# A change to a kernel

A Trainium2 kernel in raw Bass. Each change is traced through the code before it is run; then its result is given, and at the end why.

## The inputs

From the reference program:

~~~python
kernel_name = 'mk_conv_seq_d2_conv_nchw256_8c8d96'
~~~

The reference program's inputs, by name, type and shape:

~~~text
x: float32 [4, 256, 64, 64]
L0_conv_w1: float32 [128, 256, 7, 7]
L0_conv_b1: float32 [128]
L0_conv_w2: float32 [49, 128, 1, 1]
L0_conv_b2: float32 [49]
L1_conv_w1: float32 [64, 256, 1, 1]
L1_conv_g1: float32 [64]
L1_conv_b1: float32 [64]
L1_conv_w2: float32 [64, 64, 3, 3]
L1_conv_g2: float32 [64]
L1_conv_b2: float32 [64]
L1_conv_w3: float32 [256, 64, 1, 1]
L1_conv_g3: float32 [256]
L1_conv_b3: float32 [256]
~~~

## The kernel

This version passes the check below. Parts that the changes do not touch are left out, as marked.

~~~python
from contextlib import ExitStack
import numpy as np
import concourse.bass as bass
from concourse import mybir
F32 = mybir.dt.float32
F32R = mybir.dt.float32r
ALU = mybir.AluOpType
ACT = mybir.ActivationFunctionType
AX_X = mybir.AxisListType.X
P = 128
B, C, H, W = 4, 256, 64, 64
CB = C // P
K = 7
KK = K * K
KP = KK + 1
MID0 = 128
SH, SW = H // 2, W // 2
SPX = SH * SW
HALF = SPX // 2
HR = SH // 2
PAD = K // 2
NT = SH // 4
MID1 = 64
STEPS = 4 * B
EPS = 1e-5
H2_DVE = 2
# ... lines 27 to 50 stand in the diff
TSTRIDE = PXB + 4
PXSTRIDE = 2 * NT * TSTRIDE - 4
BANDS = P * (PXSTRIDE + 4)
WIN = 10
def window(h, t):
    return max(4 * t - PAD, HR * h), min(4 * t + 4 + PAD, HR * h + HR)
TILES = [[t for t in range(NT) if window(h, t)[0] < window(h, t)[1]] for h in range(2)]
# ... lines 58 to 71 stand in the diff
    y1_dram = nc.dram_tensor("y1_dram", (STEPS, MID1, SPX), F32, kind="Internal").ap()
    top = ExitStack()
    with top:
        def sem(name):
            return top.enter_context(nc.semaphore(name))
        def sb(stack, name, shape, dt=F32):
            return stack.enter_context(nc.sbuf_tensor(name, shape, dt))
        ps = top.enter_context(nc.psum_tensor("ps", [P, 8, 512], F32))
        psR = [ps[:, 0, :], ps[:, 1, :]]
        psX = [ps[:, 3, :], ps[:, 4, :]]
# ... lines 82 to 85 left out
        bn = sb(top, "bn", [P, 8])
        l0 = ExitStack()
# ... lines 88 to 97 stand in the diff
        wide = sb(l0r, "wide", [P, 4, 4, K * SW])
        up = sb(l0r, "up", [P, 4, 3 * KP])
# ... lines 100 to 111 stand in the diff
        b1bc = sb(l0a, "b1bc", [P, P])
        ones = sb(l0a, "ones", [1, P])
        b2row = sb(l0a, "b2row", [1, KP])
# ... lines 115 to 125 left out
        logit = sb(l0b, "logit", [P, 4, BANK])
        me = sb(l0b, "me", [P, BANK])
        mo = sb(l0b, "mo", [P, BANK])
        probs = sb(l0b, "probs", [P, 4, 4, KK])
# ... lines 130 to 155 left out
        zeroed, consts, masked = sem("zeroed"), sem("consts"), sem("masked")
        small_loaded, bn_loaded, w1_loaded = sem("small_loaded"), sem("bn_loaded"), [sem("w1_loaded0"), sem("w1_loaded1")]
        bands_zero, edge_done = sem("bands_zero"), sem("edge_done")
# ... lines 159 to 167 stand in the diff
        scattered, raw_loaded = sem("scattered"), [sem("raw_loaded0"), sem("raw_loaded1")]
        bt_done, band_hi_done, band_lo_done = sem("bt_done"), sem("band_hi_done"), sem("band_lo_done")
        xq_loaded = [sem("xq_loaded0"), sem("xq_loaded1")]
        xt_done, xT_hi_done, xT_lo_done = sem("xt_done"), sem("xT_hi_done"), sem("xT_lo_done")
# ... lines 172 to 186 left out
        def schedule(q):
# ... lines 188 to 191 left out
            coming = q - LAG + 1 if 0 <= q - LAG + 1 < STEPS else None
            soft = q // 2 - 1 if q % 2 == 0 and 0 <= q // 2 - 1 < PAIRS else None
            return conv, first, image, tail, coming, soft
        def positions(flat, off, step):
            return bass.AP(tensor=flat.tensor, offset=flat.offset + off,
# ... lines 197 to 207 stand in the diff
            return COMBOS * s + i + 1
        def last_unit(t):
            return max(i for i, (h, tt) in enumerate(UNITS) if tt == t)
# ... lines 211 to 234 left out
        def v2_of(rows, ty):
            at = (ty % 2) * 3 * MID1
            return psR[ty // 2][rows, at:at + 3 * MID1].rearrange("p (t m) -> p t m", m=MID1)
        def v2_blocks(v):
            even, odd = slice(0, MID1), slice(MID1, P)
            return [(v[even, 0:3, even], 1), (v[even, 0:3, odd], 0), (v[even, 3:6, odd], 2),
# ... lines 241 to 251 stand in the diff
            sp.dma_start(b2row[:, 0:KK], b2.rearrange("(a k) -> a k", a=1)).then_inc(small_loaded, 16)
            for kb in range(CB):
                sp.dma_start(w1raw[:, kb, :, :].rearrange("p c t -> p (c t)"),
# ... lines 255 to 262 stand in the diff
            cut = P * 16 * K * SW
            sp.dma_start(bands[0:cut].rearrange("(p e) -> p e", p=P), zeros).then_inc(bands_zero, 16)
# ... lines 265 to 273 left out
            def load_xq(g, pt):
# ... lines 275 to 278 left out
                else:
                    sp.wait_ge(chunk_done, 1)
                n, a = g // 4, (g // 2) % 2
                for cb in range(CB):
# ... lines 283 to 293 stand in the diff
                    if s:
                        sp.wait_ge(raw_loaded[h], 16 * 2 * s)
                n = (K - 1) * SW + K
                for row in range(4):
                    dst = bass.AP(tensor=bands.tensor, offset=32 * row * PXSTRIDE + (row + 1) * SW - PAD,
# ... lines 299 to 312 left out
                             x1[:, :, :]).then_inc(x1_stored[h], 16)
# ... lines 314 to 323 stand in the diff
                sp.dma_start(y[64 * a:64 * a + 64, 2 * n + b, :], y1_dram[i]).then_inc(y_loaded[last], 16)
            def half(q):
                conv, first, image, tail, coming, soft = schedule(q)
# ... lines 327 to 347 stand in the diff
                if image is not None:
# ... lines 349 to 357 stand in the diff
                sp.wait_ge(comb_done, COMBOS * PAIRS)
# ... lines 359 to 361 left out
            def load_ys():
                for i in range(STEPS - LAG):
# ... lines 364 to 371 stand in the diff
                sp.wait_ge(x1_stored[h], 16 * STEPS)
# ... lines 373 to 386 left out
        def _(pool):
            for t in (ident[:, :], gavg[:, :], up[:, :, :], dn[:, :, :], w2T[:, KK:KP], b2row[:, KK:KP]):
                pool.memset(t, 0.0).then_inc(consts, 1)
# ... lines 390 to 397 stand in the diff
                if i:
                    pool.wait_ge(masked, i)
                pool.affine_select(out=t, in_=t, compare_op=ALU.not_equal, fill=value, base=off, pattern=[[-1, P]],
# ... lines 401 to 458 stand in the diff
                pool.memset(t[:, :, :].bitcast(F32), 0.0).then_inc(corners, 1)
            for t in (h1_hi, h1_lo):
                for e in (0, SH):
# ... lines 462 to 469 left out
        def _(act):
            def copy(dst, src):
                return act.activation(dst, src, ACT.Copy)
            act.wait_ge(prep_pe, 3)
            for kb in range(CB):
# ... lines 475 to 509 stand in the diff
                    act.wait_ge(y_done, 2 * g + 1)
                elif g:
# ... lines 512 to 520 left out
            def xT(g, pt):
                act.wait_ge(xt_done, 4 * g + pt + 1)
                wait_slot(act, g, 2 * pt + 1)
                copy(xT_hi[:, 2 * pt % 4:2 * pt % 4 + 2, :], psXT.rearrange("p (t c) -> p t c", c=C)).then_inc(xT_hi_done, 1)
            def bandhi(g, t):
                act.wait_ge(bt_done, NT * g + t + 1)
                wait_slot(act, g, t)
                lo, hi = band_cols(t)
                copy(by_fours(band_hi[:, t % 4, band_rows(t), :]), window_of(psB[:, lo:hi])).then_inc(band_hi_done, 1)
            def yhalf(g, h):
# ... lines 531 to 533 left out
                copy(y1[:, h, :], psU[MID1:P, :]).then_inc(yhalf_done, 1)
            def exponentials(s):
                act.wait_ge(sub_done, s + 1)
                act.activation(probs[:, :, :, :], probs[:, :, :, :], ACT.Exp).then_inc(exp_done, 1)
# ... lines 538 to 564 stand in the diff
                act.wait_ge(vt_done, 2)
# ... lines 566 to 613 left out
        def _(pe):
            def mm3(dst, l_hi, l_lo, r_hi_, r_lo_, first, last, **kw):
                pe.matmul(dst, l_hi, r_hi_, start=first, stop=False, **kw)
                pe.matmul(dst, l_hi, r_lo_, start=False, stop=False, **kw)
                return pe.matmul(dst, l_lo, r_hi_, start=False, stop=last, **kw)
# ... lines 619 to 626 left out
            pe.matmul(psB[:, 0:KP], ones[:, :], b2row[:, :], start=False, stop=True).then_inc(prep_pe, 1)
            for i in range(CB * K):
                kb, v = divmod(i, K)
# ... lines 630 to 664 stand in the diff
            def band_T(g, t):
# ... lines 666 to 676 left out
            def x_T(g, pt):
                pe.wait_ge(xq_loaded[pt % 2], 64 * g + 32 * (pt // 2 + 1))
                if g or pt:
                    pe.wait_ge(xT_lo_done, 4 * g + pt)
                for t in range(2):
                    for kb in range(CB):
                        mm = pe.transpose(psXT[:, t * C + kb * P:t * C + (kb + 1) * P],
                                          xq[:, pt % 2, kb, 4 * t:4 * t + 4, g % 2::2], ident[:, :])
                mm.then_inc(xt_done, 1)
# ... lines 686 to 702 left out
            def proj(g, h):
                pe.wait_ge(x1_lo_done, 4 * g + 2 * h + 2)
                if g or h:
                    pe.wait_ge(y1_done, 2 * g + h)
                for cb in range(CB):
                    for j, r in enumerate((x1_hi, x1_lo)):
                        mm = pe.matmul(psU, v1pack[:, cb, :], r[:, cb, :],
                                       start=(cb == 0 and j == 0), stop=(cb == CB - 1 and j == 1))
# ... lines 711 to 740 stand in the diff
                for k in range(2):
                    for t in range(6 - 3 * k):
                        mm = pe.transpose(psR[k][:, t * MID1:(t + 1) * MID1], v2raw[:, :, 6 * k + t::9],
# ... lines 744 to 798 left out
        def _(dve):
            def minus(dst, a, b):
                return dve.tensor_tensor(dst, a, b, ALU.subtract)
# ... lines 802 to 820 left out
            dve.tensor_copy(w2T[:, 0:KK], psU[:, 0:KK]).then_inc(prep_dve, 1)
            dve.wait_ge(v1_hi_done, 2)
            for kb in range(CB):
                minus(v1pack[:, kb, MID1:P], psXT[:, kb * MID1:(kb + 1) * MID1],
# ... lines 825 to 873 stand in the diff
                for i, (t, r0) in enumerate(((up, 4), (dn, 3))):
                    part = logit[:, :, r0 * KP:(r0 + 3) * KP]
# ... lines 876 to 882 left out
                dve.tensor_reduce(m, lg, AX_X, ALU.max).then_inc(max_done, 1)
                dve.wait_ge(max_done, s + 1)
                minus(probs[:, :, :, :], lg, m.unsqueeze(3).to_broadcast([P, 4, 4, KK])).then_inc(sub_done, 1)
# ... lines 886 to 897 stand in the diff
                    dve.wait_ge(scattered, 64 * s)
                dve.tensor_tensor(wide.rearrange("p w r (u c) -> p w (r u) c", c=SW)[:, :, :, 0:K], p, inside[:, :, :].unsqueeze(2).to_broadcast([P, 4, 4 * K, K]), ALU.mult).then_inc(probs_done, 1)
# ... lines 900 to 903 left out
            def xT(g, pt):
                slots = slice(2 * pt % 4, 2 * pt % 4 + 2)
                dve.wait_ge(xT_hi_done, 4 * g + pt + 1)
                wait_slot(dve, g, 2 * pt + 1)
                minus(xT_lo[:, slots, :], psXT.rearrange("p (t c) -> p t c", c=C), xT_hi[:, slots, :].bitcast(F32)
                      ).then_inc(xT_lo_done, 1)
            def bandlo(g, t):
                dve.wait_ge(band_hi_done, NT * g + t + 1)
                wait_slot(dve, g, t)
                lo, hi = band_cols(t)
                minus(by_fours(band_lo[:, t % 4, band_rows(t), :]), window_of(psB[:, lo:hi]),
                      by_fours(band_hi[:, t % 4, band_rows(t), :].bitcast(F32))).then_inc(band_lo_done, 1)
# ... lines 916 to 920 left out
            def half(q):
# ... lines 922 to 934 stand in the diff
                    if c == 0 and image is not None:
                        xT(image, 0)
                    if c == 1 and soft is not None:
                        softmax_top(soft)
                    if c == 1 and tail is not None:
                        y_out(tail, 1)
                    if c == 2 and image is not None:
# ... lines 942 to 955 stand in the diff
                    rows = slice(64 * a, 64 * a + 64)
# ... lines 957 to 1042 left out
~~~

## The check

Each version is built for the chip and then run in the instruction-level simulator with its race detector on. The run must end, and the outputs must be finite and agree with the reference within bounds. A version can fail by a data race, a semaphore race, a deadlock, NaN or inf, wrong values, a read of memory that it has not written, or a refusal by the build. The simulator fills memory that was never written with NaN and refuses most reads of bytes that still belong to an earlier tile. The race detector takes semaphore waits and drains, with what follows from them, as order. Queue order serves between TensorE's matmuls and transposes, except in the row-tile case below; on another engine it does not order a compute instruction's write after an earlier compute instruction's read, whatever the distance. It also counts as data races, when nothing orders them, two engines on one PSUM bank and 32-partition quadrant, reads included; two matmuls from different row tiles of one tiling mode into one bank and quadrant; and two Pool instructions in which different Q7 cores both read or both write the same 16 partitions, the cores being counted from each operand's start partition. A wait on an engine's compute instruction covers its earlier compute instructions. Most reads of SBUF or PSUM bytes last written under another tensor's name are refused, padding included.

## Change 1, to the kernel above

~~~diff
--- before.py
+++ after.py
@@ -27,24 +27,34 @@
 X1_SLOTS = 6
 PAIRS = 2 * B
 XC = W + 2 * PAD + 2
-XLEN = SH * XC + 8
+XLEN = SH * XC + 6
 NF = K * KP
 BANK = 10 * KP
 JN = SW // 4 + 1
 SIG = 4 * JN * 16
-NW = 15
-MAIN, EVEN, ODD = 0, 1, 2
-MID, EV, OD = 0, 1, 2
-TAPS = {(MAIN, MID): (10, 11), (MAIN, EV): (7, 9), (MAIN, OD): (8, 6),
-        (EVEN, MID): (12, 13), (EVEN, EV): (0, 4), (EVEN, OD): (2, 6),
-        (ODD, MID): (14, 5), (ODD, EV): (1, 5), (ODD, OD): (3,)}
-SUMS = [(7, 0, 1), (12, 0, 2), (8, 2, 3), (14, 1, 3), (10, 7, 8), (9, 4, 5), (13, 4, 6), (11, 9, 6)]
-SUM_AFTER = [1, 2, 3, 3, 3, 5, 6, 6]
-LAST_USE = [1, 3, 2, 3, 6, 5, 7]
-CHUNKS = 18
+TWO, ONE, MINUS, HALF1, MHALF, ZERO, INF = range(7)
+TAPS = {TWO: (0, 1), ONE: (2, 3), MINUS: (4, 5), HALF1: (6, 7), MHALF: (8, 9), ZERO: (10, 11), INF: (12,)}
+NW = 13
+DIRECT = {0: 10, 3: 12, 4: 11}
+PART, WHOLE = 0, 1
+SUMS = {3: [(PART, 0, 4.0, 2, 0), (PART, 1, 4.0, 3, 1), (WHOLE, 0, 2.0, 1, 0),
+            (PART, 0, 1.0, 2, 0), (PART, 1, 1.0, 3, 1), (WHOLE, 2, 1.0, 1, 0), (WHOLE, 4, -1.0, 1, 0),
+            (PART, 0, 0.25, 2, 0), (PART, 1, 0.25, 3, 1), (WHOLE, 6, 0.5, 1, 0), (WHOLE, 8, -0.5, 1, 0)],
+        6: [(PART, 0, 4.0, 6, 4), (WHOLE, 1, 2.0, None, 0),
+            (PART, 0, 1.0, 6, 4), (WHOLE, 3, 1.0, None, 0), (WHOLE, 5, -1.0, None, 0),
+            (PART, 0, 0.25, 6, 4), (WHOLE, 7, 0.5, None, 0), (WHOLE, 9, -0.5, None, 0)]}
+WHOLES = [t[1] for v in (3, 6) for t in SUMS[v] if t[0] == WHOLE]
+MADE = {3: len(SUMS[3]), 6: len(SUMS[3]) + len(SUMS[6])}
+WHOLE_AT = [n + 1 for n, t in enumerate(SUMS[3] + SUMS[6]) if t[0] == WHOLE]
+ORDER = [(TWO, 0), (ONE, 0), (MINUS, 0), (TWO, 1), (ONE, 1), (MINUS, 1), (HALF1, 0), (MHALF, 0), (HALF1, 1), (MHALF, 1),
+         (ZERO, 0), (INF, 0), (ZERO, 1), (INF, 1)]
+BANKS = {TWO: 0, ONE: 1, MINUS: 2, HALF1: 1, MHALF: 0, ZERO: 2, INF: 1}
+CHUNKS = len(ORDER)
 NCHUNK = PAIRS * CHUNKS
 RING = 5
-SLOTS = 9
+XBUFS = 3
+TBUFS = 2
+SLOTS = CHUNKS // 2
 LAG = 3
 HALVES = 2 * PAIRS + LAG + 1
 PXB = 12 * SW
@@ -58,14 +68,14 @@
 UNITS = [(h, t) for h in range(2) for t in TILES[h]]
 def chunk_of(k):
     s, c = divmod(k, CHUNKS)
-    return s, c // 6, (c // 3) % 2, c % 3
-def has_source(k):
-    _, sig, _, part = chunk_of(k)
-    return not (sig == MAIN and part == MID)
-def sources(k):
-    return sum(has_source(i) for i in range(k + 1))
-COMBOS = 12
-(ME_MID, ME_BIAS, MO_OD, ME_EV, L0_MID, L1_MID, L0_EV, L1_OD, L2_MID, L3_MID, L2_EV, L3_OD) = range(COMBOS)
+    return s, ORDER[c][0], ORDER[c][1]
+def chunk_at(s, point, cb):
+    return CHUNKS * s + ORDER.index((point, cb))
+BY_POOL = (ONE, MINUS)
+def signals(k):
+    mine = chunk_of(k)[1] in BY_POOL
+    return sum((chunk_of(i)[1] in BY_POOL) == mine for i in range(k + 1))
+(C_ONE, C_BIAS, C_SUM, C_DIFF, C_TWO), C_HALF, C_MHALF, C_ZERO, C_INF, COMBOS = range(5), 8, 12, 16, 17, 18
 def build(nc, x, w1, b1, w2, b2, v1, g1, c1, v2, g2, c2, v3, g3, c3, out):
     bands = nc.dram_tensor("bands", (BANDS,), F32, kind="Internal").ap()
     x1_dram = nc.dram_tensor("x1_dram", (STEPS, CB, P, SPX), F32, kind="Internal").ap()
@@ -88,10 +98,9 @@
         w_hi = sb(l0, "w_hi", [P, CB, NW, NF], F32R)
         w_lo = sb(l0, "w_lo", [P, CB, NW, NF], F32R)
         ring = sb(l0, "ring", [P, RING, 2, SIG], F32R)
-        diff_e = sb(l0, "diff_e", [P, SIG])
-        diff_o = sb(l0, "diff_o", [P, SIG])
-        base = sb(l0, "base", [P, 2 * (SH * XC // 4 + 1)])
-        xraw = sb(l0, "xraw", [P, CB, XLEN])
+        xbuf = sb(l0, "xbuf", [P, XBUFS, XLEN])
+        pairs2 = sb(l0, "pairs2", [P, 4 * 8 * JN * 4])
+        whole = sb(l0, "whole", [P, TBUFS, SIG])
         l0r = ExitStack()
         v1pack = sb(l0r, "v1pack", [P, CB, P], F32R)
         bias = sb(l0r, "bias", [P, KP])
@@ -100,12 +109,13 @@
         dn = sb(l0r, "dn", [P, 4, 3 * KP])
         edge = sb(l0r, "edge", [P, 8])
         inside = sb(l0r, "inside", [P, 4, K])
-        smx = sb(l0r, "smx", [P, 3, 16])
+        smx = sb(l0r, "smx", [P, 2, 16])
         w2T = sb(l0r, "w2T", [P, KP])
         l0a = ExitStack()
         w1raw = sb(l0a, "w1raw", [P, CB, P, KK])
         wf = sb(l0a, "wf", [P, K, NF])
-        wsum = sb(l0a, "wsum", [P, 4, NF])
+        wpart = sb(l0a, "wpart", [P, 2, NF])
+        wsum = sb(l0a, "wsum", [P, 3, NF])
         w2raw = sb(l0a, "w2raw", [KK, P])
         v1raw = sb(l0a, "v1raw", [MID1, C])
         b1s = sb(l0a, "b1s", [P, 1])
@@ -159,9 +169,11 @@
         prep_pe, prep_dve = sem("prep_pe"), sem("prep_dve")
         weff_done, whi_done, wf_done, wlo_done = sem("weff_done"), sem("whi_done"), sem("wf_done"), sem("wlo_done")
         v1_hi_done, v1_lo_done = sem("v1_hi_done"), sem("v1_lo_done")
-        wsum_done, wsum_hi_done, wsum_lo_done = sem("wsum_done"), sem("wsum_hi_done"), sem("wsum_lo_done")
-        x_loaded = [sem("x_loaded0"), sem("x_loaded1")]
-        source_done, sig_hi_done, sig_lo_done, chunk_done = sem("source_done"), sem("sig_hi_done"), sem("sig_lo_done"), sem("chunk_done")
+        wmade, wsum_hi_done, wsum_lo_done = sem("wmade"), sem("wsum_hi_done"), sem("wsum_lo_done")
+        x_loaded = [sem(f"x_loaded{i}") for i in range(XBUFS)]
+        pads_done, a_done, b_done, c_done = sem("pads_done"), sem("a_done"), sem("b_done"), sem("c_done")
+        sig_dve, sig_pool, sig_step = sem("sig_dve"), sem("sig_pool"), sem("sig_step")
+        sig_hi_done, sig_lo_done, chunk_done = sem("sig_hi_done"), sem("sig_lo_done"), sem("chunk_done")
         comb_done, spilled, add_done = sem("comb_done"), sem("spilled"), sem("add_done")
         max_done, sub_done, exp_done = sem("max_done"), sem("sub_done"), sem("exp_done")
         norm_done, probs_done = sem("norm_done"), sem("probs_done")
@@ -197,11 +209,12 @@
                            ap=[list(flat.ap[0]), [step, 4 * JN], [4 * JN * step, 8], [1, 2]])
         def packed(flat):
             return flat.rearrange("p (m g b) -> p m g b", g=8, b=2)
-        def signal(k):
-            _, sig, cb, part = chunk_of(k)
-            if part == MID:
-                return positions(xraw[:, cb, :], 6, 8) if sig == MAIN else positions(base[:, :], 2, 4)
-            return packed((diff_e if part == EV else diff_o)[:, :])
+        def every_fourth(flat, t):
+            return flat[:, 2 * t:2 * t + 8 * SH * JN - 6].rearrange("p (m b) -> p m b", b=2)[:, ::4, :]
+        def xflat(i):
+            return xbuf[:, i % XBUFS, :]
+        def made(eng, k):
+            eng.wait_ge(sig_pool if chunk_of(k)[1] in BY_POOL else sig_dve, signals(k))
         def split(k, i):
             return packed(ring[:, k % RING, i, :])
         def comb(s, i):
@@ -241,11 +254,16 @@
                     (v[odd, 0:3, even], 0), (v[odd, 3:6, even], 2), (v[odd, 3:6, odd], 1)]
         @block.sync
         def _(sp):
-            def load_x(s, cb):
-                n, a = s // 2, s % 2
+            def load_x(i):
+                if i >= 2 * PAIRS:
+                    return
+                n, a, cb = i // 4, (i // 2) % 2, i % 2
+                if i >= XBUFS:
+                    k = chunk_at((i - XBUFS) // 2, INF, (i - XBUFS) % 2)
+                    sp.wait_ge(sig_dve, signals(k))
                 src = x[n, cb * P:(cb + 1) * P].rearrange("p (r a) w -> p r a w", a=2)[:, :, a, :]
-                sp.dma_start(xraw[:, cb, 0:SH * XC].rearrange("p (r c) -> p r c", c=XC)[:, :, 2 * PAD:2 * PAD + W], src
-                             ).then_inc(x_loaded[cb], 16)
+                sp.dma_start(xflat(i)[:, 0:SH * XC].rearrange("p (r c) -> p r c", c=XC)[:, :, 2 * PAD:2 * PAD + W], src
+                             ).then_inc(x_loaded[i % XBUFS], 16)
             sp.dma_start(w2raw[:, :], w2.rearrange("k o a b -> k (o a b)")).then_inc(small_loaded, 16)
             sp.dma_start(v1raw[:, :], v1.rearrange("m c a b -> m (c a b)")).then_inc(small_loaded, 16)
             sp.dma_start(b1s[:, :], b1.rearrange("(p a) -> p a", a=1)).then_inc(small_loaded, 16)
@@ -255,8 +273,9 @@
                              w1[:, kb * P:(kb + 1) * P, :, :].rearrange("o c u v -> o (c u v)")
                              ).then_inc(w1_loaded[kb], 16)
                 if kb == 0:
-                    for cb in range(CB):
-                        load_x(0, cb)
+                    for i in range(CB):
+                        load_x(i)
+            load_x(2)
             sp.wait_ge(zeroed, 1)
             total = BANDS
             zeros = wide.rearrange("p w r e -> p (w r e)")
@@ -283,11 +302,12 @@
                     src = x[n, cb * P:(cb + 1) * P].rearrange("p (r a) w -> p r a w", a=2)[:, 8 * pt:8 * pt + 8, a, :]
                     sp.dma_start(xq[:, pt % 2, cb, :, :], src).then_inc(xq_loaded[pt % 2], 16)
             def spill(s, first):
-                sp.wait_ge(comb_done, comb(s, L1_OD if first == 0 else L3_OD))
+                sp.wait_ge(comb_done, comb(s, C_ZERO - 1 if first == 1 else C_INF))
                 if s:
                     sp.wait_ge(add_done, 2 * s)
-                sp.dma_start(up[0:P - 2, first::2, :], logit[2:P, first::2, 0:3 * KP]).then_inc(spilled, 16)
-                sp.dma_start(dn[2:P, first::2, :], logit[0:P - 2, first::2, BANK - 3 * KP:BANK]).then_inc(spilled, 16)
+                cols = slice(1, 3) if first == 1 else slice(0, 4, 3)
+                sp.dma_start(up[0:P - 2, cols, :], logit[2:P, cols, 0:3 * KP]).then_inc(spilled, 16)
+                sp.dma_start(dn[2:P, cols, :], logit[0:P - 2, cols, BANK - 3 * KP:BANK]).then_inc(spilled, 16)
             def scatter(s):
                 sp.wait_ge(probs_done, s + 1)
                 for h in range(2):
@@ -314,10 +334,6 @@
             def store_y(g):
                 sp.wait_ge(y1_done, 2 * g + 2)
                 sp.dma_start(y1_dram[g], y1[:, :, :].rearrange("m h e -> m (h e)")).then_inc(y1_stored, 16)
-            def reload_x(s, cb):
-                sp.wait_ge(source_done, sources(CHUNKS * s + 12 + 3 * cb))
-                sp.wait_ge(sig_lo_done, CHUNKS * s + 3 * cb + 1)
-                load_x(s + 1, cb)
             def load_y(i, last):
                 n, a, b = i // 4, (i // 2) % 2, i % 2
                 sp.wait_ge(y1_stored, 16 * (i + 1))
@@ -327,21 +343,24 @@
                 if tail is not None:
                     store_x1(tail, 1)
                 if soft is not None:
-                    spill(soft, 1)
+                    spill(soft, 0)
                 if q == 2 * PAIRS:
                     load_v()
                 if image is not None:
                     load_xq(image, 2)
-                if q % 2 == 1 and conv is not None and conv + 1 < PAIRS:
-                    reload_x(conv, 1)
+                if q % 2 == 1 and conv is not None:
+                    load_x(2 * conv + XBUFS)
                 if tail is not None:
                     store_y(tail)
                 if image is not None:
                     load_xq(image, 3)
-                if q % 2 == 1 and conv is not None:
-                    spill(conv, 0)
+                if q == HALVES - 2:
+                    load_ys()
                 if soft is not None:
                     scatter(soft)
+                if q % 2 == 1 and conv is not None:
+                    load_x(2 * conv + 1 + XBUFS)
+                    spill(conv, 1)
                 if coming is not None:
                     load_xq(coming, 0)
                     load_raw(coming, 0)
@@ -349,9 +368,6 @@
                     store_x1(image, 0)
                 if coming is not None:
                     load_xq(coming, 1)
-                if q % 2 == 0 and conv is not None and conv + 1 < PAIRS:
-                    reload_x(conv, 0)
-                if coming is not None:
                     load_raw(coming, 1)
             def load_v():
                 sp.wait_ge(chunk_done, NCHUNK)
@@ -364,8 +380,6 @@
                     load_y(i, 0)
             for q in range(HALVES):
                 half(q)
-                if q == 2 * PAIRS:
-                    load_ys()
             for i in range(STEPS - LAG, STEPS):
                 load_y(i, 1)
             for h in range(2):
@@ -390,8 +404,8 @@
             for t in (ones[:, :], inside[:, :, :]):
                 pool.memset(t, 1.0).then_inc(consts, 1)
             for c0, c1 in ((0, 2 * PAD), (2 * PAD + W, XC)):
-                pool.memset(xraw[:, :, 0:SH * XC].rearrange("p b (r c) -> p b r c", c=XC)[:, :, :, c0:c1], 0.0).then_inc(consts, 1)
-            pool.memset(xraw[:, :, SH * XC:XLEN], 0.0).then_inc(consts, 1)
+                pool.memset(xbuf[:, :, 0:SH * XC].rearrange("p i (r c) -> p i r c", c=XC)[:, :, :, c0:c1], 0.0).then_inc(consts, 1)
+            pool.memset(xbuf[:, :, SH * XC:XLEN], 0.0).then_inc(consts, 1)
             pool.wait_ge(consts, 11)
             puts = [(ident[:, :], 1.0, 0), (gavg[:, :], 0.5, 0), (gavg[:, :], 0.5, 64), (gavg[:, :], 0.5, -64)]
             for i, (t, value, off) in enumerate(puts):
@@ -401,58 +415,56 @@
                                    channel_multiplier=1).then_inc(masked, 1)
             pool.wait_ge(masked, len(puts))
             pool.memset(wide[:, :, :, :], 0.0).then_inc(zeroed, 1)
-            def source(k):
-                s, sig, cb, part = chunk_of(k)
-                if not has_source(k):
+            def signal(k):
+                s, point, cb = chunk_of(k)
+                if point not in BY_POOL:
                     return
-                if part == MID:
-                    pool.wait_ge(x_loaded[cb], 16 * (s + 1))
-                    pool.wait_ge(source_done, sources(k - 1))
-                    pool.wait_ge(sig_lo_done, k - 2)
-                    n = SH * XC // 4 + 1
-                    at = 0 if sig == EVEN else 2
-                    a, b = (xraw[:, cb, at + d:at + d + 4 * n - 2].rearrange("p (k c) -> p k c", c=2)[:, 0::2, :] for d in (0, 2))
-                    pool.tensor_tensor(base.rearrange("p (k c) -> p k c", c=2), a, b, ALU.subtract).then_inc(source_done, 1)
-                    return
-                if sig == MAIN:
-                    pool.wait_ge(x_loaded[cb], 16 * (s + 1))
-                    at = 2 if part == EV else 6
-                    a, b = (positions(xraw[:, cb, :], at + d, 8) for d in (0, 4))
-                else:
-                    pool.wait_ge(source_done, sources(k - part))
-                    at = 0 if part == EV else 2
-                    a, b = (positions(base[:, :], at + d, 4) for d in (0, 2))
-                if k >= 3:
-                    pool.wait_ge(sig_lo_done, k - 2)
-                pool.tensor_tensor(packed((diff_e if part == EV else diff_o)[:, :]), a, b, ALU.subtract).then_inc(source_done, 1)
+                pool.wait_ge(b_done, 2 * s + cb + 1)
+                if k >= TBUFS:
+                    pool.wait_ge(sig_lo_done, k - TBUFS + 1)
+                two = pairs2.rearrange("p (m t b) -> p m t b", t=2, b=2)
+                pool.tensor_tensor(whole[:, k % TBUFS, :].rearrange("p (m b) -> p m b", b=2), two[:, :, 1, :], two[:, :, 0, :],
+                                   ALU.add if point == ONE else ALU.subtract).then_inc(sig_pool, 1)
             def sig_lo(k):
                 pool.wait_ge(sig_hi_done, k + 1)
-                pool.tensor_tensor(split(k, 1), signal(k), split(k, 0).bitcast(F32), ALU.subtract).then_inc(sig_lo_done, 1)
-            def filter_sum(i):
-                cb, j = divmod(i, len(SUMS))
-                _, a, b = SUMS[j]
-                pool.wait_ge(wf_done, K * cb + SUM_AFTER[j] + 1)
-                if i >= 4:
-                    pool.wait_ge(wsum_hi_done, i - 3)
-                    pool.wait_ge(wsum_lo_done, i - 3)
-                if i:
-                    pool.wait_ge(wsum_done, i)
-                made = [w for w, _, _ in SUMS]
-                a, b = (wf[:, w, :] if w < K else wsum[:, made.index(w) % 4, :] for w in (a, b))
-                pool.tensor_tensor(wsum[:, j % 4, :], a, b, ALU.add).then_inc(wsum_done, 1)
+                pool.tensor_tensor(split(k, 1), positions(whole[:, k % TBUFS, :], 0, 2), split(k, 0).bitcast(F32), ALU.subtract
+                                   ).then_inc(sig_lo_done, 1)
+            def c_of(i):
+                pool.wait_ge(b_done, i + 1)
+                n = 2 * (SH * XC // 2)
+                pool.tensor_tensor(xflat(i)[:, 0:n], xflat(i)[:, 4:n + 4], xflat(i)[:, 0:n], ALU.subtract).then_inc(c_done, 1)
+            def pads(i):
+                s, cb = divmod(i, 2)
+                if i + XBUFS >= 2 * PAIRS:
+                    return
+                pool.wait_ge(sig_dve, signals(chunk_at(s, INF, cb)))
+                pool.memset(xflat(i)[:, 0:2 * PAD], 0.0).then_inc(pads_done, 1)
+                pool.memset(xflat(i)[:, XC - 2:XC - 2 + (SH - 1) * XC].rearrange("p (r c) -> p r c", c=XC)[:, :, 0:8], 0.0).then_inc(pads_done, 1)
+                pool.memset(xflat(i)[:, SH * XC - 2:XLEN], 0.0).then_inc(pads_done, 1)
+            def filter_lo(i):
+                cb, j = divmod(i, len(WHOLES))
+                pool.wait_ge(wsum_hi_done, i + 1)
+                w = WHOLES[j]
+                pool.tensor_tensor(w_lo[:, cb, w, :], wsum[:, i % 3, :], w_hi[:, cb, w, :].bitcast(F32), ALU.subtract
+                                   ).then_inc(wsum_lo_done, 1)
+            def slot(k):
+                if 0 <= k + RING - 1 < NCHUNK:
+                    signal(k + RING - 1)
+                if 0 <= k + RING - 2 < NCHUNK:
+                    sig_lo(k + RING - 2)
+                for i in range(2 * PAIRS):
+                    if k == chunk_at(i // 2, TWO, i % 2) - RING + 3:
+                        c_of(i)
+                    if k == chunk_at(i // 2, INF, i % 2) - RING + 2:
+                        pads(i)
             for i in range(5):
-                filter_sum(i)
-            for k in range(RING):
-                source(k)
-                if k:
-                    sig_lo(k - 1)
-            for i in range(5, CB * len(SUMS)):
-                filter_sum(i)
+                filter_lo(i)
+            for k in range(1 - RING, 0):
+                slot(k)
+            for i in range(5, CB * len(WHOLES)):
+                filter_lo(i)
             for k in range(NCHUNK):
-                if k + RING < NCHUNK:
-                    source(k + RING)
-                if k + RING - 1 < NCHUNK:
-                    sig_lo(k + RING - 1)
+                slot(k)
             pool.wait_ge(chunk_done, NCHUNK)
             pool.wait_ge(sig_lo_done, NCHUNK)
             for t in (v2_hi, v2_lo, v3_hi, v3_lo):
@@ -475,35 +487,31 @@
                 copy(v1pack[:, kb, 0:MID1], psXT[:, kb * MID1:(kb + 1) * MID1]).then_inc(v1_hi_done, 1)
             act.wait_ge(consts, 11)
             def sig_hi(k):
-                s, sig, cb, part = chunk_of(k)
-                if has_source(k):
-                    act.wait_ge(source_done, sources(k))
-                else:
-                    act.wait_ge(x_loaded[cb], 16 * (s + 1))
+                made(act, k)
                 if k >= RING:
                     act.wait_ge(chunk_done, k - RING + 1)
-                copy(split(k, 0), signal(k)).then_inc(sig_hi_done, 1)
-            def sum_hi(i):
-                cb, j = divmod(i, len(SUMS))
-                act.wait_ge(wsum_done, i + 1)
-                copy(w_hi[:, cb, SUMS[j][0], :], wsum[:, j % 4, :]).then_inc(wsum_hi_done, 1)
+                copy(split(k, 0), positions(whole[:, k % TBUFS, :], 0, 2)).then_inc(sig_hi_done, 1)
+            def whole_hi(i):
+                cb, j = divmod(i, len(WHOLES))
+                act.wait_ge(wmade, MADE[6] * cb + WHOLE_AT[j])
+                copy(w_hi[:, cb, WHOLES[j], :], wsum[:, i % 3, :]).then_inc(wsum_hi_done, 1)
             for i in range(CB * K):
                 cb, v = divmod(i, K)
                 act.wait_ge(weff_done, i + 1)
-                copy(w_hi[:, cb, v, :], psX[i % 2][:, 0:NF]).then_inc(whi_done, 1)
+                if v in DIRECT:
+                    copy(w_hi[:, cb, DIRECT[v], :], psX[i % 2][:, 0:NF]).then_inc(whi_done, 1)
                 if cb:
-                    act.wait_ge(wsum_done, LAST_USE[v] + 1)
+                    act.wait_ge(wmade, MADE[3] if v <= 3 else MADE[6])
                 copy(wf[:, v, :], psX[i % 2][:, 0:NF]).then_inc(wf_done, 1)
-                for j in range(len(SUMS)):
-                    if SUM_AFTER[j] == v - 1:
-                        sum_hi(len(SUMS) * cb + j)
-                if cb == 0 and v == 4:
-                    for k in range(RING - 1):
+                if v in (4, 5):
+                    for j in range(3 * (v - 4), min(3 * (v - 3), 5)):
+                        whole_hi(len(WHOLES) * cb + j)
+                if v == 6:
+                    for j in range(5, 10):
+                        whole_hi(len(WHOLES) * cb + j)
+                if (cb, v) == (0, 6):
+                    for k in range(RING - 2):
                         sig_hi(k)
-                if v == K - 1:
-                    for j in range(len(SUMS)):
-                        if SUM_AFTER[j] == v:
-                            sum_hi(len(SUMS) * cb + j)
             def x_out(g, h):
                 act.wait_ge(unit_done, len(UNITS) * g + (5 if h == 0 else 10))
                 if h == 1:
@@ -538,27 +546,34 @@
             def half(q):
                 conv, first, image, tail, coming, soft = schedule(q)
                 for c in range(SLOTS):
-                    if conv is not None and first + c + RING - 1 < NCHUNK:
-                        sig_hi(first + c + RING - 1)
+                    if image is not None:
+                        if c in (0, 1, 2):
+                            bandhi(image, c)
                     if c == 0 and tail is not None:
                         x_out(tail, 1)
-                    if c < NT and image is not None:
-                        bandhi(image, c)
                     if c == 0 and image is not None:
                         xT(image, 0)
+                    if c == 2 and image is not None:
+                        xT(image, 1)
+                    if c == 3 and image is not None:
+                        bandhi(image, 3)
+                    if conv is not None and first + c + RING - 2 < NCHUNK:
+                        sig_hi(first + c + RING - 2)
                     if c == 1 and tail is not None:
                         yhalf(tail, 1)
-                    if c == 2 and image is not None:
-                        xT(image, 1)
                     if c == 2 and soft is not None:
                         exponentials(soft)
+                    if c == 3 and image is not None:
+                        bandhi(image, 4)
                     if c == 4 and image is not None:
                         xT(image, 2)
+                        bandhi(image, 5)
                     if c == 5 and image is not None:
+                        bandhi(image, 6)
                         x_out(image, 0)
                     if c == 6 and image is not None:
                         xT(image, 3)
-                    if c == 7 and image is not None:
+                        bandhi(image, 7)
                         yhalf(image, 0)
             def prepare():
                 act.wait_ge(corners, 4)
@@ -630,35 +645,35 @@
                 if v == 0:
                     pe.wait_ge(w1_loaded[kb], 16)
                 if i >= 2:
-                    pe.wait_ge(wlo_done, i - 1)
+                    pe.wait_ge(wf_done, i - 1)
+                    if (i - 2) % K in DIRECT:
+                        pe.wait_ge(wlo_done, len(DIRECT) * ((i - 2) // K) + sorted(DIRECT).index((i - 2) % K) + 1)
                 for p in range(K):
                     mm = pe.matmul(psX[i % 2][:, p * KP:(p + 1) * KP], w1raw[:, kb, :, (K - 1 - p) * K + v], w2T[:, :],
                                    start=True, stop=True)
                 mm.then_inc(weff_done, 1)
             def conv_part(k, part):
-                s, sig, cb, prod = chunk_of(k)
-                taps = TAPS[sig, prod]
+                s, point, cb = chunk_of(k)
+                taps = TAPS[point]
                 if part == 0:
                     if k in (0, 3):
-                        pe.wait_ge(wlo_done, K * (cb + 1))
-                        pe.wait_ge(wsum_hi_done, len(SUMS) * (cb + 1))
-                        pe.wait_ge(wsum_lo_done, len(SUMS) * (cb + 1))
+                        pe.wait_ge(wlo_done, len(DIRECT) * (cb + 1))
+                        pe.wait_ge(wsum_hi_done, len(WHOLES) * (cb + 1))
+                        pe.wait_ge(wsum_lo_done, len(WHOLES) * (cb + 1))
                     pe.wait_ge(sig_lo_done, k + 1)
                     if cb == 0:
-                        if sig == MAIN:
+                        if point in (TWO, ONE, MINUS):
                             if s:
-                                pe.wait_ge(comb_done, comb(s - 1, (L3_MID, L2_EV, L3_OD)[prod]))
-                        elif sig == EVEN:
-                            pe.wait_ge(comb_done, comb(s, (ME_MID, ME_EV, MO_OD)[prod]))
+                                pe.wait_ge(comb_done, comb(s - 1, {TWO: C_ZERO - 1, ONE: C_INF, MINUS: C_ZERO}[point]))
                         else:
-                            pe.wait_ge(comb_done, comb(s, (L1_MID, L0_EV, L1_OD)[prod]))
+                            pe.wait_ge(comb_done, comb(s, {HALF1: C_ONE, MHALF: C_HALF - 1, ZERO: C_DIFF, INF: C_MHALF - 1}[point]))
                 todo = [(q, rho) for q in range(len(taps)) for rho in range(4)]
                 cut = len(todo) // 2
                 for q, rho in todo[:cut] if part == 0 else todo[cut:]:
                     at = 16 * (JN * rho + q)
                     hi, lo = (ring[:, k % RING, i, at:at + P] for i in range(2))
                     w = taps[q]
-                    mm = mm3(ps[:, prod, KP * rho:KP * rho + NF], hi, lo, w_hi[:, cb, w, :], w_lo[:, cb, w, :],
+                    mm = mm3(ps[:, BANKS[point], KP * rho:KP * rho + NF], hi, lo, w_hi[:, cb, w, :], w_lo[:, cb, w, :],
                              (cb, q, rho) == (0, 0, 0), (cb, q, rho) == (CB - 1, len(taps) - 1, 3), skip_group_check=True)
                 if part == 1:
                     mm.then_inc(chunk_done, 1)
@@ -711,30 +726,37 @@
                 mm.then_inc(y_done, 1)
             def half(q):
                 conv, first, image, tail, coming, soft = schedule(q)
-                for c in range(SLOTS):
-                    if image is not None and c < NT:
-                        band_T(image, c)
-                    if conv is not None:
-                        conv_part(first + c, 0)
-                    if c == 1 and tail is not None:
-                        proj(tail, 1)
+                for part in range(2 * SLOTS + 1):
                     if image is not None:
-                        if c in (0, 2, 4):
-                            x_T(image, c // 2)
-                        if c == 5:
+                        if part in (0, 2, 4):
+                            band_T(image, part // 2)
+                        if part in (1, 5, 8):
+                            x_T(image, part // 3)
+                        if part == 4:
+                            unit(image, 0)
+                        if part in (6, 7):
+                            band_T(image, part - 3)
+                            unit(image, part - 5)
+                        if part == 9:
+                            band_T(image, 5)
+                            unit(image, 3)
+                        if part == 10:
                             unit(image, 4)
-                        if c == 6:
+                            band_T(image, 6)
+                        if part == 12:
                             unit(image, 5)
                             x_T(image, 3)
-                        if c == 7:
+                        if part == 13:
+                            band_T(image, 7)
                             proj(image, 0)
-                        if c == 8:
-                            unit(image, 7)
-                    if conv is not None:
-                        conv_part(first + c, 1)
-                    if image is not None:
-                        for i in {2: (0,), 3: (1,), 4: (2, 3), 7: (6,), 8: (8, 9)}.get(c, ()):
-                            unit(image, i)
+                            unit(image, 6)
+                        if part == 14:
+                            for i in (7, 8, 9):
+                                unit(image, i)
+                    if part == 3 and tail is not None:
+                        proj(tail, 1)
+                    if conv is not None and part < 2 * SLOTS:
+                        conv_part(first + part // 2, part % 2)
             def prepare():
                 pe.wait_ge(v_loaded, 16 * 4)
                 pe.wait_ge(comb_done, COMBOS * PAIRS)
@@ -825,49 +847,106 @@
                       v1pack[:, kb, 0:MID1].bitcast(F32)).then_inc(v1_lo_done, 1)
             dve.wait_ge(prep_pe, 4)
             dve.tensor_copy(bias[:, :], psB[:, 0:KP]).then_inc(prep_dve, 1)
-            def sum_lo(i):
-                cb, j = divmod(i, len(SUMS))
-                dve.wait_ge(wsum_hi_done, i + 1)
-                w = SUMS[j][0]
-                minus(w_lo[:, cb, w, :], wsum[:, j % 4, :], w_hi[:, cb, w, :].bitcast(F32)).then_inc(wsum_lo_done, 1)
+            counted = [0]
+            def filter_op(out, factor, a, b):
+                if counted[0]:
+                    dve.wait_ge(wmade, counted[0])
+                dve.scalar_tensor_tensor(out=out, in0=a, scalar=factor, in1=b, op0=ALU.mult, op1=ALU.add).then_inc(wmade, 1)
+                counted[0] += 1
+            def filters(cb, v):
+                dve.wait_ge(wf_done, K * cb + v + 1)
+                for kind, to, factor, a, b in SUMS[v]:
+                    if kind == PART:
+                        filter_op(wpart[:, to, :], factor, wf[:, a, :], wf[:, b, :])
+                        continue
+                    i = len(WHOLES) * cb + WHOLES.index(to)
+                    if i >= 3:
+                        dve.wait_ge(wsum_lo_done, i - 2)
+                    filter_op(wsum[:, i % 3, :], factor, wf[:, 5, :] if a is None else wpart[:, a, :], wpart[:, b, :])
+            def signal(k):
+                s, point, cb = chunk_of(k)
+                i = 2 * s + cb
+                if point in BY_POOL:
+                    return
+                if k >= TBUFS:
+                    dve.wait_ge(sig_lo_done, k - TBUFS + 1)
+                dst = whole[:, k % TBUFS, :].rearrange("p (m b) -> p m b", b=2)
+                at = [every_fourth(xflat(i), t) for t in range(6)]
+                def make(factor, a, b, done):
+                    dve.scalar_tensor_tensor(out=dst, in0=a, scalar=factor, in1=b, op0=ALU.mult, op1=ALU.add).then_inc(done, 1)
+                if point == TWO:
+                    dve.wait_ge(x_loaded[i % XBUFS], 16 * (i // XBUFS + 1))
+                    if i >= XBUFS:
+                        dve.wait_ge(pads_done, 3 * (i - XBUFS + 1))
+                    make(-1.25, at[3], at[5], sig_step)
+                    dve.wait_ge(sig_step, i + 1)
+                    make(0.25, at[1], dst, sig_dve)
+                    return
+                dve.wait_ge(c_done, i + 1)
+                factor, a, b = {HALF1: (0.5, 1, 2), MHALF: (-0.5, 1, 2), ZERO: (-0.25, 0, 2), INF: (-0.25, 1, 3)}[point]
+                make(factor, at[a], at[b], sig_dve)
+            def ab_of(i):
+                s, cb = divmod(i, 2)
+                dve.wait_ge(sig_dve, signals(chunk_at(s, TWO, cb)))
+                n = 2 * (SH * XC // 2 + 2)
+                flat = xflat(i)
+                dve.scalar_tensor_tensor(out=flat[:, 0:n], in0=flat[:, 0:n], scalar=-2.0, in1=flat[:, 2:n + 2],
+                                         op0=ALU.mult, op1=ALU.add).then_inc(a_done, 1)
+                dve.wait_ge(a_done, i + 1)
+                if i:
+                    dve.wait_ge(sig_pool, signals(chunk_at((i - 1) // 2, MINUS, (i - 1) % 2)))
+                a, b = (flat[:, o:o + SH * XC].rearrange("p (m c) -> p m c", c=8)[:, :, 0:4] for o in (2, 6))
+                dve.scalar_tensor_tensor(out=pairs2.rearrange("p (m c) -> p m c", c=4), in0=a, scalar=-0.25, in1=b,
+                                         op0=ALU.mult, op1=ALU.add).then_inc(b_done, 1)
+            def signal_slot(k):
+                k += RING - 1
+                if 0 <= k < NCHUNK:
+                    signal(k)
+                    s, point, cb = chunk_of(k)
+                    if point == TWO:
+                        ab_of(2 * s + cb)
             for i in range(CB * K):
                 cb, v = divmod(i, K)
-                dve.wait_ge(whi_done, i + 1)
-                dve.wait_ge(wf_done, i + 1)
-                minus(w_lo[:, cb, v, :], psX[i % 2][:, 0:NF], w_hi[:, cb, v, :].bitcast(F32)).then_inc(wlo_done, 1)
-                for j in range(len(SUMS)):
-                    if SUM_AFTER[j] == v - 1:
-                        sum_lo(len(SUMS) * cb + j)
-                if v == K - 1:
-                    for j in range(len(SUMS)):
-                        if SUM_AFTER[j] == v:
-                            sum_lo(len(SUMS) * cb + j)
+                if v in DIRECT:
+                    w = DIRECT[v]
+                    dve.wait_ge(whi_done, len(DIRECT) * cb + sorted(DIRECT).index(v) + 1)
+                    dve.wait_ge(wf_done, i + 1)
+                    minus(w_lo[:, cb, w, :], psX[i % 2][:, 0:NF], w_hi[:, cb, w, :].bitcast(F32)).then_inc(wlo_done, 1)
+                if v in (3, 6):
+                    filters(cb, v)
+                if (cb, v) == (0, 4):
+                    for k in range(1 - RING, 0):
+                        signal_slot(k)
             def bank(i):
                 return ps[:, i, 0:BANK]
             def combine(s, i):
-                chunk = {ME_MID: 3, ME_BIAS: 3, MO_OD: 5, ME_EV: 5, L0_MID: 9, L1_MID: 9, L0_EV: 10, L1_OD: 11,
-                         L2_MID: 15, L3_MID: 15, L2_EV: 16, L3_OD: 17}[i]
-                dve.wait_ge(chunk_done, CHUNKS * s + chunk + 1)
+                point = (ONE, ONE, MINUS, MINUS, TWO, TWO, TWO, TWO, HALF1, HALF1, HALF1, HALF1,
+                         MHALF, MHALF, MHALF, MHALF, ZERO, INF)[i]
+                dve.wait_ge(chunk_done, chunk_at(s, point, CB - 1) + 1)
                 if s or i:
                     dve.wait_ge(comb_done, COMBOS * s + i)
-                if i == L0_MID and s:
-                    dve.wait_ge(sub_done, s)
-                if i == ME_MID:
-                    dve.tensor_copy(me[:, :], bank(MID)).then_inc(comb_done, 1)
+                m = bank(BANKS[point])
+                if i == C_ONE:
+                    dve.tensor_scalar(me[:, :], m, -2 / 3, None, ALU.mult).then_inc(comb_done, 1)
                     return
-                if i == ME_BIAS:
+                if i == C_BIAS:
                     own = me[:, 3 * KP:7 * KP].rearrange("p (r k) -> p r k", k=KP)
                     dve.tensor_tensor(own, own, bias[:, :].unsqueeze(1).to_broadcast([P, 4, KP]), ALU.add).then_inc(comb_done, 1)
                     return
-                lg = [logit[:, w, :] for w in (0, 2, 1, 3)]
-                dst, a, b, op = {MO_OD: (mo, me[:, :], OD, ALU.subtract),
-                                 ME_EV: (me, me[:, :], EV, ALU.add),
-                                 L0_MID: (lg[0], me[:, :], MID, ALU.add), L1_MID: (lg[1], mo[:, :], MID, ALU.add),
-                                 L0_EV: (lg[0], lg[0], EV, ALU.add), L1_OD: (lg[1], lg[1], OD, ALU.subtract),
-                                 L2_MID: (lg[2], me[:, :], MID, ALU.subtract), L3_MID: (lg[3], mo[:, :], MID, ALU.subtract),
-                                 L2_EV: (lg[2], lg[2], EV, ALU.subtract), L3_OD: (lg[3], lg[3], OD, ALU.add)}[i]
-                dst = dst[:, :]
-                dve.tensor_tensor(dst, a, bank(b), op).then_inc(comb_done, 1)
+                if i == C_TWO and s:
+                    dve.wait_ge(sub_done, s)
+                if i in (C_SUM, C_DIFF):
+                    dst, src, factor = (mo, me, -2 / 9) if i == C_SUM else (me, me, 2 / 9)
+                    dst, src = dst[:, :], src[:, :]
+                elif i < C_HALF:
+                    y = i - C_TWO
+                    dst, src, factor = logit[:, y, :], (me if y % 2 else mo)[:, :], 2 / 45 * 2 ** y
+                else:
+                    y, factor = ((i - C_HALF, 16 / 9 / 2 ** (i - C_HALF)) if i < C_MHALF else
+                                 (i - C_MHALF, 16 / 15 / (-2) ** (i - C_MHALF)) if i < C_ZERO else
+                                 (0, -2.0) if i == C_ZERO else (3, 1.0))
+                    dst = src = logit[:, y, :]
+                dve.scalar_tensor_tensor(out=dst, in0=m, scalar=factor, in1=src, op0=ALU.mult, op1=ALU.add).then_inc(comb_done, 1)
             def softmax_top(s):
                 dve.wait_ge(spilled, 64 * (s + 1))
                 dve.wait_ge(comb_done, COMBOS * (s + 1))
@@ -886,12 +965,12 @@
             def softmax_end(s):
                 dve.wait_ge(exp_done, s + 1)
                 m = smx.rearrange("p i (w r) -> p i w r", r=4)
-                dve.tensor_reduce(m[:, 1], probs[:, :, :, :], AX_X, ALU.add).then_inc(norm_done, 1)
+                dve.tensor_reduce(m[:, 0], probs[:, :, :, :], AX_X, ALU.add).then_inc(norm_done, 1)
                 dve.wait_ge(norm_done, 3 * s + 1)
-                dve.reciprocal(smx[:, 2, :], smx[:, 1, :]).then_inc(norm_done, 1)
+                dve.reciprocal(smx[:, 1, :], smx[:, 0, :]).then_inc(norm_done, 1)
                 dve.wait_ge(norm_done, 3 * s + 2)
                 dve.tensor_tensor(probs[:, :, :, :], probs[:, :, :, :],
-                                  m[:, 2].unsqueeze(3).to_broadcast([P, 4, 4, KK]), ALU.mult).then_inc(norm_done, 1)
+                                  m[:, 1].unsqueeze(3).to_broadcast([P, 4, 4, KK]), ALU.mult).then_inc(norm_done, 1)
                 dve.wait_ge(norm_done, 3 * s + 3)
                 p = probs.rearrange("p w r (u v) -> p w (r u) v", v=K)
                 if s:
@@ -922,13 +1001,13 @@
                 conv, first, image, tail, coming, soft = schedule(q)
                 for c in range(SLOTS):
                     if soft is not None and c == 0:
-                        combine(soft, L3_OD)
+                        combine(soft, C_INF)
                     if conv is not None:
-                        todo = ({4: (ME_MID, ME_BIAS), 6: (MO_OD, ME_EV)} if q % 2 == 0 else
-                                {1: (L0_MID, L1_MID), 2: (L0_EV,), 3: (L1_OD,), 7: (L2_MID, L3_MID), 8: (L2_EV,)})
+                        todo = ({5: (C_ONE, C_BIAS), 6: range(C_SUM, C_HALF)} if q % 2 == 0 else
+                                {2: range(C_HALF, C_MHALF), 3: range(C_MHALF, C_ZERO), 6: (C_ZERO,)})
                         for i in todo.get(c, ()):
                             combine(conv, i)
-                    if image is not None and c < NT:
+                    if image is not None and c in (0, 1, 2):
                         bandlo(image, c)
                     if c == 0 and tail is not None:
                         x_out(tail, 1)
@@ -942,14 +1021,21 @@
                         xT(image, 1)
                     if c == 2 and soft is not None:
                         softmax_end(soft)
+                    if c == 3 and image is not None:
+                        bandlo(image, 3)
+                        bandlo(image, 4)
                     if c == 4 and image is not None:
                         xT(image, 2)
+                        bandlo(image, 5)
                     if c == 5 and image is not None:
+                        bandlo(image, 6)
                         x_out(image, 0)
                     if c == 6 and image is not None:
                         xT(image, 3)
-                    if c == 7 and image is not None:
+                        bandlo(image, 7)
                         y_out(image, 0)
+                    if conv is not None:
+                        signal_slot(first + c)
             def prepare():
                 dve.wait_ge(v_hi_done, 8)
                 for a in range(2):
~~~

### Trace

1. The diff, hunk by hunk.
 - Constants: XLEN 2310, NW 13, seven points in `ORDER` (14 chunks a pair), `BANKS` on PSUM banks 0 to 2, XBUFS 3, TBUFS 2, SLOTS 7, COMBOS 18.
 - Allocation: `diff_e`, `diff_o`, `base` and `xraw` go; `xbuf`, `pairs2`, `whole` and `wpart` come; `wsum` and `smx` shrink by one row each.
 - Semaphores: `wmade`, `pads_done`, `a_done`, `b_done`, `c_done`, `sig_dve`, `sig_pool`, `sig_step`, and three `x_loaded`.
 - Sync: `load_x(i)` over three buffers; spill columns; `load_ys` moved.
 - Pool: pads memset, `signal`, `sig_lo`, `c_of`, `pads`, `filter_lo`, `slot`.
 - Activation: `sig_hi`, `whole_hi`, the filter loop, `half` reordered.
 - TensorE: `wlo_done` waits, conv waits, `half` in 15 parts.
 - Vector: `filters`, `signal`, `ab_of`, `signal_slot`, `combine`, softmax rows, `half`.

2. Space, bytes per partition. Sources before: 2·576·4 + 1154·4 + 2·2312·4 = 27,720. After: 3·2310·4 + 1152·4 + 2·576·4 = 36,936. Growth is 9,216. `w_hi` and `w_lo` lose 2·2·2·350·4 = 11,200; `smx` loses 64; `wsum` with `wpart` gains 1,400. The net is 648 fewer, so space closes.

3. Shapes. `every_fourth` takes 8·32·9 − 6 = 2298 elements, 1149 pairs, every fourth gives 288, and `whole` holds 576/2 = 288. At t = 5 the end is 2308, under 2310. In `ab_of`, n = 2308 and the shifted read ends at 2310. `pairs2` receives 288·4 = 1152. `c_of` reads up to 2308. Bounds close.

4. Are the signal and filter formulas those of the seven points 2, 1, −1, 1/2, −1/2, 0, infinity? With M(x) = x(x²−1)(x²−1/4)(x−2), the row for 2 is 0.25, −1.25, 1 on taps 1, 3, 5, which `make(-1.25, at[3], at[5], ...)` and `make(0.25, at[1], dst, ...)` form. The combine factors are 1/M′: 1/22.5 = 2/45, −2/3, −2/9, 16/9, 16/15, −2, with infinity 1.0 into row 3. The code has each. `SUMS[3]` yields g0+4g2 and 2·(g1+4g3) for 2, and likewise for the rest. Values close.

5. Who writes the pad columns of `xbuf` before the Vector engine reads them? Pool memsets them under `consts`, 6+2+2+1 = 11. Vector does not name `consts` here, but its loop waits on `wf_done`, raised by Activation after `act.wait_ge(consts, 11)`. This closes for buffers 0 to 2. For i ≥ 3, `dve.wait_ge(pads_done, 3 * (i - XBUFS + 1))` closes it; the pad regions 0–6, 70+72r for 8, and 2302–2310 do not meet the DMA's columns.

6. Bank reuse: HALF1 on bank 1 waits for C_ONE, MHALF on bank 0 for C_HALF − 1, ZERO on bank 2 for C_DIFF, INF on bank 1 for C_MHALF − 1. Each is the last combine reading that bank. TWO, ONE and MINUS of the next pair wait for C_ZERO − 1, C_INF and C_ZERO. These close.

7. The filter start-up, by hand, cb = 0. WHOLE_AT is 3, 6, 7, 10, 11, 13, 15, 16, 18, 19. Vector at v = 3 does its `minus`, raising `wlo_done` to 2, then `filters(0, 3)`. Its fourth whole waits `wsum_lo_done` 1, which Pool's `filter_lo(0)` raises after Activation's `whole_hi(0)` at v = 4. Activation reaches v = 4 when `weff_done` is 5; TensorE's i = 4 needs only `wf_done` 3. The fifth whole waits 2, met by the same path. Does this stick? No: `whole_hi(0..2)` need `wmade` 3, 6, 7, all made before the first wait. After it `wmade` is 11.

8. Vector at v = 4: `minus`, `wlo_done` 3. Then `if (cb, v) == (0, 4): for k in range(1 - RING, 0): signal_slot(k)`, with RING 5, so k = −4 to −1 and chunks 0 to 3. Chunk 0 is (TWO, 0): x_loaded[0] 16 arrives, `sig_dve` becomes 1, then `ab_of(0)` sets `b_done` 1. Chunks 1 and 2 are Pool's and return at once. Chunk 3 is (TWO, 1), and `if k >= TBUFS: dve.wait_ge(sig_lo_done, k - TBUFS + 1)` waits for `sig_lo_done` ≥ 2.

9. Who raises `sig_lo_done` to 2? Pool, after `filter_lo(0..4)`, runs slots −4 to −1. Slot −3 does `signal(1)` (b_done 1 is met) and `sig_lo(0)`; slot −2 does `signal(2)`, then `sig_lo(1)`. `sig_lo(0)` begins with `pool.wait_ge(sig_hi_done, k + 1)`, so it needs `sig_hi(0)` from Activation.

10. Where does Activation issue `sig_hi(0)`? Only at `if (cb, v) == (0, 6): for k in range(RING - 2): sig_hi(k)`. In that same iteration, ahead of it in program order, stands `if v == 6: for j in range(5, 10): whole_hi(...)`. `whole_hi(5)` executes `act.wait_ge(wmade, MADE[6] * cb + WHOLE_AT[j])`, which is `wmade` ≥ 13.

11. Who raises `wmade` from 11 to 13? Only `filter_op` on Vector, in `filters(0, 6)`, called at v = 6 of the Vector loop. Vector is held in v = 4 by step 8. Could the prefill be past chunk 3 by some other order? The instructions are issued in one queue and the wait for 2 precedes everything at v = 5 and 6. Could `sig_hi(0)` be issued from `half`? `half` comes after the filter loop. No other increment of `sig_lo_done` or `wmade` is printed in the changed code.

12. The cycle is thus: Vector waits `sig_lo_done` 2; Pool waits `sig_hi_done` 1 in `sig_lo(0)`; Activation waits `wmade` 13; only Vector can give it. `sig_hi(0)` stays unissued although chunk 0's data is ready in `whole`. TensorE stops a little later, at i = 8, which needs `wf_done` 7, or at i = 9, which needs `wlo_done` 4. All figures are constants, so timing cannot avoid it. The Trainium skill's hang page names an unsatisfiable set of semaphore waits as a usual cause of a kernel hang.

13. The rest, briefly. The steady state keeps distances: Vector's chunk first+c+4 needs `sig_lo` of first+c+2, whose `sig_hi` comes a slot earlier on Activation. `load_x(3)` and `load_x(4)` wait on the INF signals of buffers 0 and 1, issued in half 1. No cycle shows there. `c_of` rewrites its buffer only after `b_done`, which follows Vector's reads.

14. Ranking. The arithmetic, bounds, space and bank waits traced above close. The start-up cycle of steps 8 to 12 is certain on every schedule and is met before any convolution chunk, so the forecast is that the run stops in a deadlock.

Verdict before the run: it deadlocks (chance of passing: 4 in 100).

### Result

The version deadlocked.

~~~text
DeadlockException: Deadlock detected!
simulate(): machine quiescent with 16 timeline(s) still parked — deadlock:
  core 0 I-1220: parked on SemWait { wait: SyncWait { sync_type: semaphore, id: 117, ant_name: Some("wmade"), wait_mode: sem_ge_imm, wait_value: Some(13), wait_reg: None }, receive_overhead_ns: 8 }
  core 0 I-2844: parked on SemWait { wait: SyncWait { sync_type: semaphore, id: 113, ant_name: Some("wf_done"), wait_mode: sem_ge_imm, wait_value: Some(8), wait_reg: None }, receive_overhead_ns: 12 }
  core 0 I-730: parked on SemWait { wait: SyncWait { sync_type: semaphore, id: 130, ant_name: Some("sig_hi_done"), wait_mode: sem_ge_imm, wait_value: Some(1), wait_reg: None }, receive_overhead_ns: 35 }
[cut]
~~~

## Trying a fix

Step 12 found this cycle: `wmade` 13 is Activation in `whole_hi(5)`, `sig_hi_done` 1 is Pool in `sig_lo(0)`, `wf_done` 8 is TensorE at i = 9. Vector's line is cut. Activation must issue the prefill `sig_hi` before `whole_hi(5)`; delaying Vector's prefill behind `filters(0, 6)` would starve `filter_lo(5)`.

~~~diff
--- before.py
+++ after.py
@@ -507,10 +507,10 @@
                     for j in range(3 * (v - 4), min(3 * (v - 3), 5)):
                         whole_hi(len(WHOLES) * cb + j)
+                if (cb, v) == (0, 6):
+                    for k in range(RING - 2):
+                        sig_hi(k)
                 if v == 6:
                     for j in range(5, 10):
                         whole_hi(len(WHOLES) * cb + j)
-                if (cb, v) == (0, 6):
-                    for k in range(RING - 2):
-                        sig_hi(k)
             def x_out(g, h):
                 act.wait_ge(unit_done, len(UNITS) * g + (5 if h == 0 else 10))
~~~

Activation reaches v = 6 with `weff_done` 7, which needs only `wlo_done` 3. `sig_hi(0)` to `sig_hi(2)` then let Pool raise `sig_lo_done` to 3, Vector leave chunk 3 and enter `filters(0, 6)`, and Pool reach `filter_lo(5)`. Counts and space stay unchanged. The risk is a second fault in the steady state, in left-out waits or in the numerical bounds, which this stop hid; the printed waits show none. Chance of passing: 77 in 100.

The patched version passed the check.

The run confirms that the moved loop frees the start-up and that no second fault stops the check; the patched version was not run on a chip. The patch cures the fault; `whole_hi(5)` to `whole_hi(9)` now stand behind three prefill copies. "needs only `wlo_done` 3" is false: TensorE's i = 6 also waits for `wf_done` 5. `sig_hi(0)` and `sig_hi(1)` must precede `whole_hi(5)`; `sig_hi(2)` could stand just before `whole_hi(8)`.

## Why change 1 failed

The deciding rule is in the code: on one engine an increment cannot come before a wait that stands ahead of it in program order, so that wait must not depend on it through the other engines.

Before the change, Activation issued its prefill `sig_hi` at `cb == 0 and v == 4`. Vector's filter loop held no signal prefill and made no wait for `sig_lo_done`. The sums were made on Pool, and Vector's `sum_lo(5)` did depend, through `wsum_hi_done` 6 and `filter_sum(5)`, on Pool's signal prefill; but Activation issued that prefill's `sig_hi` at v = 4, ahead of its first wait for `filter_sum(5)`, at v = 6, so no cycle closed. A chip would hang too; the Trainium skill's hang page lists unsatisfiable waits as a cause.

The trace in hindsight. The forecast was right, and steps 8 to 11 decided it. Step 12 is loose on TensorE, where i = 8 cannot be the stop: "at i = 8, which needs `wf_done` 7, or at i = 9, which needs `wlo_done` 4". Activation's `wf` copy at v = 6 precedes `whole_hi(5)`, so `wf_done` is 7 and i = 8 passes; i = 9 stops at its `wf_done` wait, before its `wlo_done` wait. The pass of the patched version settles, for the check only, the doubts on shapes, space, banks and steady state in steps 2 to 6 and 13. No second fault was named. Step 13's "issued in half 1" rested on `first`, which `schedule` sets in left-out lines.

To carry over. When a software pipeline's prefill is interleaved with a start-up loop on several engines, follow each engine's program order through the prefill with semaphore values and look for an increment placed behind a wait that depends on it.
